# Parallel block: layer norm, causal rotary attention, top-8 expert feed-forward, residual sum

A Trainium2 kernel in raw Bass, and a series of changes to it. Each change is traced through the code, then its result is given.

The kernel normalises 1024 tokens, runs causal attention over four groups of four heads, and sends each token through 8 of 64 experts, adding both results to the input. PE makes scores and projections in PSUM, ACT does the exponentials and many evacuations, DVE does the maxima, routing and sums, and Pool scatters rows into `xd` and gathers results from `yd`. The work of the score maxima is spread by `attention_order` over the steps of the groups, and the expert phase is inserted before group `BEFORE_EXPERTS`. SP moves staged queries, keys, negated maxima, expert weights and rows. Explicit semaphores order all of it, and three slots of `qz` and `kz` are shared by the four groups.

## The inputs

The reference program's inputs, by name, type and shape:

~~~text
L0_attn_x: float32 [1, 1024, 256]
L0_attn_wq: float32 [256, 256]
L0_attn_wk: float32 [256, 256]
L0_attn_wv: float32 [256, 256]
L0_attn_wo: float32 [256, 256]
L0_ffn_gate_weight: float32 [64, 256]
L0_ffn_w_gate: float32 [64, 256, 96]
L0_ffn_w_up: float32 [64, 256, 96]
L0_ffn_w_down: float32 [64, 96, 256]
~~~

## The kernel

This version passes the check below. Parts that the changes do not touch are left out, as marked.

~~~python
from contextlib import ExitStack
import concourse.bass as bass
from concourse import mybir
F32 = mybir.dt.float32
F32R = mybir.dt.float32r
BF16 = mybir.dt.bfloat16
I32 = mybir.dt.int32
U32 = mybir.dt.uint32
ALU = mybir.AluOpType
ACT = mybir.ActivationFunctionType
AX = mybir.AxisListType
P = 128
N = 1024
D = 256
NT = N // P
DC = D // P
H = 16
DK = D // H
HG = 4
G = H // HG
VW = 32
VC = 20
E = 64
K = 8
I = 96
W_ROW = DC * 2 * I
EXTRA = 32
CAP = P + EXTRA
EG = 4
NG = E // EG
SPARE_AT = E * P
SPILL_AT = E * CAP
SPILL_GROUPS = 16
XROWS = SPILL_AT + SPILL_GROUPS * EG * P
FILLED = SPILL_AT + EG * P
GBUFS = 4
FILL = 8 * P
FILLS = -(-FILLED // FILL)
Y_FILL = 6 * P
Y_FILLS = (XROWS - FILLED) // Y_FILL
MASKED = -1.0e30
TAKEN = -3.0e38
EPS = 1e-5
LN_BATCHES = (0, 2, 5, NT)
BOUNDED = "the table is made of experts clamped to E - 1"
B_BANKS, PV_BANK, A_BANKS = (0, 1, 2), 3, (5, 6, 7)
RING, GU_BANKS, EXTRA_BANK = (0, 1, 2), (5, 3), 7
HALF = N // 2
CT = NT // 2
AHEAD = HG * 12
FIRST_STEPS = 6
OUT_START = 12
NEG_LAG = 2
STAGE_DMAS = 5
SLOTS = 3
BEFORE_EXPERTS = 2
def a_units(i):
    width = (i + 1) * P
    return [(0, width)] if width <= 512 else [(0, 512), (512, width - 512)]
def halves(kt):
    return [(max(kt * P, lo), lo + HALF) for lo in (0, HALF) if kt * P < lo + HALF]
def attention_order():
    stream = []
    for g in range(G):
        tiles = list(reversed(range(NT)))
        if g == 0:
            tiles = tiles[CT:] + tiles[:CT]
        for n, i in enumerate(tiles):
            for j in range(HG):
                stream.append((i + 1, [("max", g, i, j, u) for u in range(len(a_units(i)))]))
                if j == NEG_LAG and n == CT:
                    stream.append((0, [("neg", g, tiles[0] // CT)]))
                if j == NEG_LAG and n == 0 and g > 1:
                    stream.append((0, [("neg", g - 1, 0)]))
        if g in (0, G - 1):
            stream.append((0, [("neg", g, tiles[-1] // CT)]))
    group_work = HG * NT * (NT + 1) // 2
    at, taken = {}, 0
    for g in range(-1, G + 1):
        weight = [step + 1 + (step or (NT if g > 0 else 0)) for step in range(NT)]
        for step in range(NT):
            for j in range(HG):
                here = at[(g, step, j)] = []
                if step == 1 and j == HG - 1 and g >= 1:
                    here += [("post", g - 1, q) for q in range(2)]
                if (g, step, j) == (0, 7, 3):
                    here.append(("table",))
# ... lines 88 to 91 left out
                if g < 0:
                    first = HG * CT * (CT + 1) // 2
                    share = first * (j + 1) // HG if step == 0 else \
                        first + (group_work + AHEAD - first) * min(step, FIRST_STEPS) // FIRST_STEPS
                else:
                    share = group_work * (g + 1) + AHEAD + group_work * (
                        sum(weight[:step]) * HG + weight[step] * (j + 1)) // (sum(weight) * HG)
                while stream and (taken < share or stream[0][0] == 0):
                    work, units = stream.pop(0)
# ... lines 101 to 103 left out
def ring_order():
    order = [("x", 0, 0), ("x", 0, 1)]
    for n in range(NG + 1):
        for p in range(2):
            order += [("x", n + 1, p)] if n < NG else []
            order += [("y", n, p)]
    return order
def build(nc, x, cos, sin, w_in, w_out, w_gu, w_down, out):
    ctx = ExitStack()
    with ctx:
        def sb(name, shape, dt=F32):
            return ctx.enter_context(nc.sbuf_tensor(name, shape, dt))
        def sem(name):
            return ctx.enter_context(nc.semaphore(name))
        def dram(name, shape, dt=F32):
            return nc.dram_tensor(name, shape, dt).ap()
        WIN = 3 * D + E
        LUMP = 2 * P
        qk_parts = dram("qk_parts", [2 * D, 2, N])
        xd = dram("expert_rows", [XROWS, D])
        yd = dram("expert_results", [XROWS, D])
        x_sb = sb("x_sb", [P, NT, D])
        rows = sb("rows", [P, NT, D])
# ... lines 127 to 185 left out
        def front_sb(name, shape, dt=F32):
            return front.enter_context(nc.sbuf_tensor(name, shape, dt))
# ... lines 188 to 202 left out
        wdn = [d_first[:, :], probs_flat[:, at[0]:at[0] + at[1]]]
        xe = [x_first[:, :], probs_flat[:, at[0] + at[1]:sum(at)]]
        same = probs_flat[:, sum(at):sum(at) + NT * E].rearrange("p (t e) -> p t e", e=E)
        slot0 = [sb("qz0", [P, 2, HG, HALF], F32R), sb("kz0", [P, 2, HG, HALF], F32R)]
        second = ExitStack()
        slot1 = [second.enter_context(nc.sbuf_tensor(name, [P, 2, HG, HALF], F32R)) for name in ("qz1", "kz1")]
# ... lines 209 to 217 left out
        def hidden_part(n):
            return work[0:I, h_at + n * h_size:h_at + (n + 1) * h_size].rearrange("p (e n) -> p e n", e=2)
# ... lines 220 to 222 left out
        part_hi = third.enter_context(nc.sbuf_tensor("part_hi", [P, 2, 4, LUMP], F32R))
        part_lo = third.enter_context(nc.sbuf_tensor("part_lo", [P, 2, 4, LUMP], F32R))
# ... lines 225 to 228 left out
        ps = ctx.enter_context(nc.psum_tensor("ps", [P, 8, 512], F32))
# ... lines 230 to 261 left out
        s_negd = [[sem(f"negmax_placed{b}{c}") for c in range(2)] for b in range(SLOTS)]
        s_bp = sem("scores_made")
        s_be = sem("probs_ready")
        s_pv = sem("pv_done")
# ... lines 266 to 283 left out
        s_xm = [sem(f"main_rows_loaded{b}") for b in range(2)]
        s_xx = [sem(f"spare_rows_loaded{b}") for b in range(2)]
        s_wg = [sem(f"gate_up_loaded{b}") for b in range(2)]
        s_wd = [sem(f"down_loaded{b}") for b in range(2)]
        s_spill = sem("spill_group_loaded")
        s_X = sem("pair_transposed")
        s_Xx = sem("spare_transposed")
        s_Xe = [sem(f"pair_xT_ready{p}") for p in range(2)]
        s_Xxe = sem("spare_xT_ready")
        s_gu = sem("pair_gate_up")
        s_th = sem("pair_tanh")
        s_sg = sem("pair_silu")
        s_h = sem("pair_hidden")
        s_dn = sem("pair_down")
        s_dnx = sem("spare_down")
        s_ye = sem("pair_result")
        s_yxe = sem("spare_result")
        s_yst = [sem(f"results_stored{b}") for b in range(2)]
        s_yxst = [sem(f"spare_results_stored{b}") for b in range(2)]
        s_ydone = sem("all_results_stored")
        s_g = [sem(f"results_gathered{b}") for b in range(GBUFS)]
        s_w8 = sem("token_weights")
        s_comb = sem("token_tile_combined")
        s_out = sem("stored")
        CONSTS = 11
        CLEARS = (4, 4, 2)
        a_at = attention_order()
        a_order = [unit for units in a_at.values() for unit in units]
        a_no = {unit: n for n, unit in enumerate(a_order)}
        a_before = sum(len(units) for (g, _, _), units in a_at.items() if g < BEFORE_EXPERTS)
        neg_order = [unit[1:] for unit in a_order if unit[0] == "neg"]
        negs_before = sum(unit[0] == "neg" for unit in a_order[:a_before])
        ring = ring_order()
        ring_no = {turn: n for n, turn in enumerate(ring)}
        def a_bank(unit):
            return ps[:, A_BANKS[a_no[unit] % len(A_BANKS)], :]
        b_order = [(g, kt, j, lo) for g in range(G) for kt in reversed(range(NT)) for j in range(HG)
                   for lo, _ in halves(kt)]
        b_numbers = {unit: n for n, unit in enumerate(b_order)}
        def b_no(g, kt, j, lo=None):
            return b_numbers[(g, kt, j, halves(kt)[-1][0] if lo is None else lo)]
        def head_rows(tile, g, j, tile_no, rows_):
            c, t = divmod(tile_no, CT)
            return tile[g % SLOTS][0:rows_, c, j, t * P:(t + 1) * P]
        def ring_bank(kind, n, p):
            turn = ring_no[(kind, n, p)] if n <= NG else 2 * (kind == "y") + p
            return ps[:, RING[turn % len(RING)], :]
        def wait_ring(eng, kind, n, p):
            turn = ring_no[(kind, n, p)] - len(RING)
            if turn >= 0:
                was, m, q = ring[turn]
                eng.wait_ge(s_Xe[q], m + 1) if was == "x" else eng.wait_ge(s_ye, 2 * m + q + 1)
        def gate_up_banks(p):
            return ps[0:I, GU_BANKS[p]:GU_BANKS[p] + 2, :]
        def token_half(tile, c, row=64):
            return tile[row:P, c, :, :].rearrange("p h n -> p (h n)")
        def loop_groups(eng, more, body):
            with eng.Fori(1, SPILL_GROUPS) as s:
                with eng.If(s <= more):
                    body(s)
        def load_more(eng):
            return eng.value_load(steps_i[0:1, 0:1], min_val=0, max_val=SPILL_GROUPS - 1)
        block = ctx.enter_context(nc.Block())
        @block.sync
        def _(sp):
# ... lines 349 to 356 left out
            def store_parts(m):
                for w, (tile, ready) in enumerate(((part_hi, s_hi), (part_lo, s_lo))):
                    sp.wait_ge(ready, 2 * m + 2)
                    sp.dma_start(qk_parts[:, w, :].rearrange("(b p) n -> p b n", p=P)[:, :, m * LUMP:(m + 1) * LUMP],
                                 tile[:, m % 2, :, :].bitcast(F32)).then_inc(s_parts[m % 2], 16)
            def stage(g, c):
                n = slice(c * HALF, (c + 1) * HALF)
                f = D + g * HG * DK
                sp.wait_ge(s_clear[g % SLOTS], CLEARS[g % SLOTS])
                parts = qk_parts[f:f + HG * DK, :, n]
                for r, step, src in ((0, 1, parts), (32, 2, parts[:, 1:2]), (33, 2, parts[:, 0:1])):
                    sp.dma_start(kz[g % SLOTS][r:r // 32 * 32 + 32:step, c, :, :].bitcast(F32),
                                 src.rearrange("(j f) w n -> (f w) j n", j=HG)).then_inc(s_staged[g % SLOTS][c], 16)
                f = g * HG * DK
                for r in (0, 32):
                    sp.dma_start(qz[g % SLOTS][r:r + 2 * DK, c, :, :].bitcast(F32),
                                 qk_parts[f:f + HG * DK, :, n].rearrange("(j f) w n -> (f w) j n", j=HG),
                                 ).then_inc(s_staged[g % SLOTS][c], 16)
            def place_negmax(g, c):
                sp.wait_ge(s_neg, neg_order.index((g, c)) + 1)
                for r, src in ((96, neg_hi), (97, neg_lo)):
                    sp.dma_start(qz[g % SLOTS][r:r + 1, c, :, :].bitcast(F32).rearrange("o h (i q) -> o (h i) q", q=P),
                                 src[:, g % 2, c, :].bitcast(F32)).then_inc(s_negd[g % SLOTS][c], 16)
            for m in range(NT // 2):
                store_parts(m)
                if m == 1:
                    for b in range(2):
                        sp.wait_ge(s_parts[b], 32)
                    stage(0, 0)
            for b in range(2):
                sp.wait_ge(s_parts[b], 64)
            stage(0, 1)
            stage(1, 1)
            stage(1, 0)
            def load_gate_up(n):
                sp.dma_start(wgu[n % 2], w_gu[n].rearrange("p e w -> p (e w)")).then_inc(s_wg[n % 2], 16)
            def load_down(n):
                sp.dma_start(wdn[n % 2][0:I, :], w_down[n].rearrange("i e d -> i (e d)")).then_inc(s_wd[n % 2], 16)
            def main_rows(tensor, first):
                return tensor[first:first + EG * P, :].rearrange("(e p) d -> p e d", p=P)
            def load_rows(n):
                b = n % 2
                sp.dma_start(xe[b][:, 0:EG * D].rearrange("p (e d) -> p e d", d=D),
                             main_rows(xd, n * EG * P)).then_inc(s_xm[b], 16)
                sp.dma_start(xe[b][:, EG * D:(EG + 1) * D],
                             xd[SPARE_AT + n * P:SPARE_AT + (n + 1) * P, :]).then_inc(s_xx[b], 16)
            def stage_last():
                sp.wait_ge(s_bp, b_no(0, 0, HG - 1) + 1)
                stage(3, 1)
                stage(3, 0)
            place_negmax(*neg_order[0])
            load_gate_up(0)
            load_down(0)
            stage(2, 1)
            stage(2, 0)
            place_negmax(*neg_order[1])
            for g, c in neg_order[2:negs_before]:
                if (g, c) == (2, 1):
                    stage_last()
                place_negmax(g, c)
            if (2, 1) not in neg_order[2:negs_before]:
                stage_last()
            sp.wait_ge(s_scat, 16 * NT * K)
            load_rows(0)
            sp.wait_ge(s_pv, BEFORE_EXPERTS * NT)
            load_rows(1)
            load_gate_up(1)
            load_down(1)
            def spill_weights(first):
                _, v = nc.values_load_multi_w_load_instructions(
                    table_gi[0:1, bass.ds(first, 2 * EG)], engines=[mybir.EngineType.SP],
                    min_val=0, max_val=NG - 1, skip_runtime_bounds_check_because=BOUNDED)
                for e in range(EG):
                    n, i = v[2 * e], nc.s_assert_within(v[2 * e + 1], 0, EG - 1,
                                                        skip_runtime_bounds_check_because=BOUNDED)
                    sp.dma_start(wgu[0][:, e * W_ROW:(e + 1) * W_ROW],
                                 w_gu[bass.ds(n, 1), :, bass.ds(i, 1), :].rearrange("a p b w -> (a p) (b w)"),
                                 ).then_inc(s_spill, 16)
                    sp.dma_start(wdn[0][0:I, e * D:(e + 1) * D],
                                 w_down[bass.ds(n, 1), :, bass.ds(i, 1), :].rearrange("a p b w -> (a p) (b w)"),
                                 ).then_inc(s_spill, 16)
            def spill_rows(first):
                sp.dma_start(xe[0][:, 0:EG * D].rearrange("p (e d) -> p e d", d=D),
                             xd[bass.ds(first, EG * P), :].rearrange("(e p) d -> p e d", p=P)).then_inc(s_spill, 16)
            def store_pair(n, p, first):
                sp.wait_ge(s_ye, n * 2 + p + 1)
                b = n % 2 if isinstance(n, int) else 0
                sp.dma_start(yd[bass.ds(first, 2 * P), :].rearrange("(e p) d -> p e d", p=P),
                             y_sb[b][:, p * 2 * D:(p + 1) * 2 * D].rearrange("p (e d) -> p e d", d=D),
                             ).then_inc(s_yst[b], 16)
            def store_spare(n):
                sp.wait_ge(s_yxe, n + 1)
                sp.dma_start(yd[SPARE_AT + n * P:SPARE_AT + (n + 1) * P, :], yx_sb[n % 2]).then_inc(s_yxst[n % 2], 16)
# ... lines 450 to 458 left out
                    load_rows(n + 3)
                if n == 0:
                    sp.wait_ge(s_X, 2)
                    sp.wait_ge(s_Xx, 1)
                    load_rows(2)
                if n == NG - 3:
                    sp.wait_ge(s_table, 1)
                    spill_rows(SPILL_AT)
                store_pair(n, 0, first)
                store_pair(n, 1, first + 2 * P)
                if n < NG:
                    store_spare(n)
                    sp.wait_ge(s_dnx, n + 1)
                if n + 2 < NG:
                    load_down(n + 2)
                if n == NG - 2:
                    spill_weights(0)
            sp.wait_ge(s_yfilled, 16 * Y_FILLS)
            more = load_more(sp)
            def spill_group(s):
                sp.wait_ge(s_yst[0], s * 32 + 16 * NG)
                spill_weights(s * (2 * EG))
                spill_rows(s * (EG * P) + SPILL_AT)
                for p in range(2):
                    store_pair(s + NG, p, s * (EG * P) + (SPILL_AT + p * 2 * P))
            loop_groups(sp, more, spill_group)
            sp.wait_ge(s_yst[0], more * 32 + (16 * NG + 32))
            sp.wait_ge(s_yst[1], 16 * NG)
            for b in range(2):
                sp.wait_ge(s_yxst[b], 16 * (NG // 2))
            sp.sem_inc(s_ydone, 1)
            for g, c in neg_order[negs_before:]:
                place_negmax(g, c)
            for t in range(NT):
                sp.wait_ge(s_res, t // 2 + 1)
                sp.wait_ge(s_comb, t + 1)
                sp.dma_start(out.rearrange("(t p) d -> t p d", p=P)[t], x_sb[:, t, :]).then_inc(s_out, 16)
            sp.wait_ge(s_out, 16 * NT)
        @block.gpsimd
        def _(pool):
            chained = [0]
            def link(ins):
                chained[0] += 1
                ins.then_inc(s_pchain, 1)
                pool.wait_ge(s_pchain, chained[0])
            pool.memset(zero[:, :], 0.0).then_inc(s_zero, 1)
            link(pool.memset(ident[:, :], 0.0))
            pool.affine_select(out=ident[:, :], in_=ident[:, :], compare_op=ALU.not_equal, fill=1.0, base=0,
                               pattern=[[-1, P]], channel_multiplier=1).then_inc(s_ident, 1)
            link(pool.memset(minus_half[:, :], -0.5))
            def spare_keys(b, w):
                pool.memset(token_half(kz[b], w, 0).bitcast(F32), 1.0).then_inc(s_clear[b], 1)
            def spare_queries(b, w):
                pool.memset(token_half(qz[b], w, 0).bitcast(F32), 0.0).then_inc(s_clear[b], 1)
            spare_keys(0, 0)
            for n, (lo, hi) in enumerate(zip(LN_BATCHES, LN_BATCHES[1:])):
                pool.wait_ge(s_var, hi)
                pool.tensor_tensor(rstd[:, lo:hi], var_eps[:, lo:hi], minus_half[:, lo:hi], ALU.pow).then_inc(s_rstd, 1)
                if n == 0:
                    spare_keys(0, 1)
                    pool.memset(ones[:, :], 1.0).then_inc(s_ones, 1)
            def constants(n):
                if n == 0:
# ... lines 522 to 552 left out
                    pool.wait_ge(s_qkT, t - 1)
                pool.tensor_tensor(qk_rot[:, t % 2, :], rope_c[:, t % 2, :], rope_s[:, t % 2, :],
                                   ALU.add).then_inc(s_rot, 1)
                constants(t)
            for w in range(2):
                spare_keys(1, w)
                spare_queries(1, w)
            pool.wait_ge(s_filled, 16 * FILLS)
            for t in range(NT):
                pool.wait_ge(s_sloti, t + 1)
                for k in range(K):
                    pool.indirect_dma_start(xd[:, :], bass.IndirectOffsetOnAxis(ap=slot_i[:, t, k:k + 1], axis=0),
                                            rows[:, t, :], None).then_inc(s_scat, 16)
            pool.wait_ge(s_ydone, 1)
            pool.wait_ge(s_yfilled, 16 * Y_FILLS)
            for t in range(NT):
                if t >= GBUFS:
                    pool.wait_ge(s_comb, t - GBUFS + 1)
                for k in range(K):
                    pool.indirect_dma_start(gathered[t % GBUFS][:, k, :], None, yd[:, :],
                                            bass.IndirectOffsetOnAxis(ap=slot_i[:, t, k:k + 1], axis=0),
                                            ).then_inc(s_g[t % GBUFS], 16)
        @block.scalar
        def _(act):
            act.dma_start(cos_sb[:, :, :], cos).then_inc(s_rope_tab, 16)
            act.dma_start(sin_sb[:, :, :], sin).then_inc(s_rope_tab, 16)
            act.wait_ge(s_zero, 1)
            def zeros(lo, hi, n):
                return zero[lo:hi, :].rearrange("p (a n) -> p a n", a=1).to_broadcast([hi - lo, n, 512])
            def fill(n):
                r = n * FILL
                count = min(FILL, FILLED - r) // (2 * P)
                act.dma_start(xd[r:r + count * 2 * P, :].rearrange("(p a b) d -> p a (b d)", p=P, b=2),
                              zeros(0, P, count)).then_inc(s_filled, 16)
            def fill_results(n):
                r = FILLED + n * Y_FILL
                act.dma_start(yd[r:r + Y_FILL, :].rearrange("(p a b) d -> p a (b d)", p=P, b=2),
                              zeros(0, P, Y_FILL // (2 * P))).then_inc(s_yfilled, 16)
            def spare_queries(b, w):
                act.activation(token_half(qz[b], w).rearrange("p (a n) -> p a n", n=512), zeros(64, P, HG),
                               ACT.Copy).then_inc(s_clear[b], 1)
            spare_queries(0, 0)
            spare_queries(0, 1)
            def xT_out(t):
                act.wait_ge(s_xT, t + 1)
                act.activation(xnT[:, :, t * P:(t + 1) * P],
                               ps[:, t % 2, 0:DC * P].rearrange("p (c n) -> p c n", n=P), ACT.Copy).then_inc(s_xTe, 1)
            def v_out(t):
                act.wait_ge(s_projv, t + 1)
                bank = ps[:, 4 + t % 2, :]
                act.activation(logits[:, t, :], bank[:, D:D + E], ACT.Copy)
                act.activation(v_aug[:, t, :, 0:DK], bank[:, 0:D].rearrange("p (h c) -> p h c", c=DK),
                               ACT.Copy).then_inc(s_vlog, 1)
            def hi_out(t):
                m = t // 2
                act.wait_ge(s_qkT, t + 1)
                if m >= 2:
                    act.wait_ge(s_parts[m % 2], 32 * (m // 2))
                act.activation(part_hi[:, m % 2, :, t % 2 * P:(t % 2 + 1) * P],
                               ps[:, 6 + t % 2, :].rearrange("p (b n) -> p b n", n=P), ACT.Copy).then_inc(s_hi, 1)
            xT_out(0)
            for t in range(NT):
                if t + 1 < NT:
# ... lines 616 to 620 left out
            hi_out(NT - 1)
            for n in range(NT, FILLS):
                fill(n)
            for b in range(2):
# ... lines 625 to 629 left out
            def exps(g, step, j):
# ... lines 631 to 633 left out
                for lo, hi in halves(kt):
                    n = b_no(g, kt, j, lo)
                    act.wait_ge(s_bp, n + 1)
                    act.activation(probs[:, step % 2, j, lo:hi],
                                   ps[:, B_BANKS[n % len(B_BANKS)], lo % HALF:(hi - 1) % HALF + 1],
                                   ACT.Exp, scale=DK ** -0.5).then_inc(s_be, 1)
            def att_out(g):
                act.wait_ge(s_pv, (g + 1) * NT)
                if g >= 1:
                    act.wait_ge(s_ap, a_no[("post", g - 1, 1)] + 1)
                act.activation(att_raw[:, :], ps[:, PV_BANK:PV_BANK + 2, :].rearrange("p a b -> p (a b)"),
                               ACT.Copy).then_inc(s_acc, 1)
            def tanh(n, p, width):
                act.wait_ge(s_gu, n * 2 + p + 1)
                act.activation(th[p][:, :, 0:width], gate_up_banks(p)[:, :, 0:width], ACT.Tanh,
                               scale=0.5).then_inc(s_th, 1)
            def xT_pair(n):
                act.wait_ge(s_X, n * 2 + 1)
                if isinstance(n, int) and n >= 2:
                    act.wait_ge(s_gu, 2 * n - 3)
                act.activation(xT[n % 2 if isinstance(n, int) else 0][:, 0:2, :, 0:P],
                               ring_bank("x", n if isinstance(n, int) else NG + 1, 0)
                               .rearrange("p (e c n) -> p e c n", e=2, c=DC), ACT.Copy).then_inc(s_Xe[0], 1)
            def result(n, p):
                b = n % 2 if isinstance(n, int) else 0
                act.wait_ge(s_dn, n * 2 + p + 1)
                if isinstance(n, int) and n >= 2:
                    act.wait_ge(s_yst[b], 32 * (n // 2))
                act.activation(y_sb[b][:, p * 2 * D:(p + 1) * 2 * D],
                               ring_bank("y", n if isinstance(n, int) else NG + 1, p), ACT.Copy).then_inc(s_ye, 1)
            def spare_result(n):
                act.wait_ge(s_dnx, n + 1)
                if n >= 2:
                    act.wait_ge(s_yxst[n % 2], 16 * (n // 2))
                act.activation(yx_sb[n % 2], ps[:, EXTRA_BANK, D:2 * D], ACT.Copy).then_inc(s_yxe, 1)
# ... lines 669 to 682 left out
                def spill_group(s):
                    xT_pair(s + NG)
                    for p in range(2):
                        tanh(s + NG, p, P)
                    for p in range(2):
                        result(s + NG, p)
                loop_groups(act, more, spill_group)
            for g in range(G):
                if g == BEFORE_EXPERTS:
                    att_out(g - 1)
                    experts()
                for step in range(NT):
# ... lines 695 to 700 left out
                    if g == 0 and step == 0:
                        act.wait_ge(s_d, 1)
                        act.activation(weight_map[:, :, :], weight_map[:, :, :], ACT.Exp).then_inc(s_e, 1)
                    if g > 0 and step == 0 and g != BEFORE_EXPERTS:
                        att_out(g - 1)
            att_out(G - 1)
# ... lines 707 to 710 left out
        def _(pe):
            def x_transpose(t):
                pe.wait_ge(s_xn, t + 1)
                if t >= 2:
                    pe.wait_ge(s_xTe, t - 1)
                for c in range(DC):
                    last = pe.transpose(ps[:, t % 2, c * P:(c + 1) * P], rows[:, t, c * P:(c + 1) * P], ident[:, :])
                last.then_inc(s_xT, 1)
# ... lines 719 to 765 left out
            pe.wait_ge(s_lo, NT)
            def a_free(unit):
                n = a_no[unit]
                if n >= len(A_BANKS):
                    pe.wait_ge(s_ad, n - len(A_BANKS) + 1)
                return a_bank(unit)
            def max_scores(g, i, j, u):
                lo, width = a_units(i)[u]
# ... lines 774 to 780 left out
            def neg_transpose(g, c):
                bank = a_free(("neg", g, c))
                if c == 1:
                    pe.wait_ge(s_mx, g + 1)
# ... lines 785 to 788 left out
            def scores(g, kt, j):
                for lo, hi in halves(kt):
                    n = b_no(g, kt, j, lo)
                    if n >= len(B_BANKS):
                        pe.wait_ge(s_be, n - len(B_BANKS) + 1)
# ... lines 794 to 797 left out
                    if lo == kt * P:
                        last = pe.matmul(bank[:, a:a + P], ident_b[:, :], mask_kq[:, :], start=False, stop=True,
                                         skip_group_check=True)
                    last.then_inc(s_bp, 1)
            def pv(g, step, half):
                kt = NT - 1 - step
                if half == 0:
                    pe.wait_ge(s_be, b_no(g, kt, HG - 1) + 1)
                    if step == 0:
                        if g >= 1:
# ... lines 808 to 827 left out
            def spread_columns():
                bank = a_free(("table",))
                pe.wait_ge(s_ones, 1)
                pe.wait_ge(s_spread, 1)
                pe.matmul(bank[:, 0:2 * P], ones[:, :], spread[:, :, :].rearrange("p a b -> p (a b)"),
                          start=True, stop=True).then_inc(s_ap, 1)
            def att_transpose(t):
                bank = a_free(("att", t))
                pe.wait_ge(s_att, 4)
                pe.transpose(bank[:, 0:P], att[:, t, 0:P], ident[:, :]).then_inc(s_ap, 1)
            def out_first(t):
                bank = a_free(("out", t))
                pe.wait_ge(s_ad, a_no[("att", t)] + 1)
                pe.matmul(bank[:, 0:D], attT_first[:, t * P:(t + 1) * P], w_out_sb[:, 0, :],
                          start=True, stop=True).then_inc(s_ap, 1)
# ... lines 843 to 850 left out
            def transpose_pair(n, p):
                if p == 0 and n < NG:
                    pe.wait_ge(s_xm[n % 2], 16 * (n // 2 + 1))
                if p == 0 and n == NG:
                    pe.wait_ge(s_spill, 16 * (2 * EG + 1))
                wait_ring(pe, "x", n, p)
                pair_rows(n, p)
# ... lines 858 to 865 left out
            def gate_up(n, p, width):
                b = n % 2 if isinstance(n, int) else 0
                pe.wait_ge(s_Xe[p], n + 1)
                if width > P and p == 0:
                    pe.wait_ge(s_Xxe, n + 1)
                    pe.wait_ge(s_wg[b], 16 * (n // 2 + 1))
                if not (isinstance(n, int) and n == 0):
                    pe.wait_ge(s_h, n * 2 + (p - 1))
                for e in range(2):
# ... lines 875 to 889 left out
            def spare_down(n):
                pe.wait_ge(s_Xxe, min(n + 2, NG))
                for e in range(EG):
                    last = pe.matmul(ps[EXTRA * e:EXTRA * (e + 1), EXTRA_BANK, D:2 * D], hh[e // 2][:, e % 2, P:CAP],
                                     wdn[n % 2][0:I, e * D:(e + 1) * D], start=True, stop=True, skip_group_check=True)
                last.then_inc(s_dnx, 1)
            def experts():
                pe.wait_ge(s_ad, a_before)
                transpose_pair(0, 0)
                transpose_pair(0, 1)
                transpose_spare(0)
                pe.wait_ge(s_acc, BEFORE_EXPERTS)
                for n in range(NG + 1):
                    width = CAP if n < NG else P
# ... lines 904 to 931 left out
                pe.wait_ge(s_yxe, NG)
            make = {"max": max_scores, "neg": neg_transpose, "post": post, "table": spread_columns,
                    "att": att_transpose, "out": out_first}
            for g in range(-1, G + 1):
                if g == BEFORE_EXPERTS:
                    for half in range(2):
                        pv(g - 1, NT - 1, half)
                    experts()
                for step in range(NT):
# ... lines 941 to 947 left out
                    for j in range(HG):
# ... lines 949 to 952 left out
                        if j % 2 == 1 and 0 <= g < G and step >= 1:
                            pv(g, step - 1, j // 2)
                        if j % 2 == 1 and g >= 1 and g != BEFORE_EXPERTS and step == 0:
                            pv(g - 1, NT - 1, j // 2)
            for q in range(2):
# ... lines 958 to 968 left out
        def _(dve):
            chained = [0]
            def link(ins):
                chained[0] += 1
                ins.then_inc(s_vchain, 1)
                dve.wait_ge(s_vchain, chained[0])
            def measure(t):
                dve.wait_ge(s_x[t], 16)
                link(dve.bn_stats(stats[:, t, :], x_sb[:, t, :]))
                link(dve.bn_aggr(moments[:, t, :], stats[:, t, :]))
                dve.tensor_scalar(var_eps[:, t:t + 1], moments[:, t, 1:2], EPS, None, ALU.add).then_inc(s_var, 1)
            def normalise(t):
                dve.wait_ge(s_rstd, sum(t >= border for border in LN_BATCHES))
                dve.tensor_scalar(rows[:, t, :], x_sb[:, t, :], moments[:, t, 0:1], rstd[:, t:t + 1],
                                  ALU.subtract, ALU.mult).then_inc(s_xn, 1)
# ... lines 984 to 989 left out
                def table(tab):
                    return tab[:, t, :].rearrange("p (a c) -> p a c", a=1).to_broadcast([P, heads, DK])
# ... lines 992 to 1004 left out
            def top(t):
                dve.wait_ge(s_vlog, t + 1)
                dve.max(top_v[:, t, :], logits[:, t, :]).then_inc(s_top, 1)
            def replace(t):
                dve.wait_ge(s_top, t + 1)
                dve.match_replace(slot_map[:, t, :], top_v[:, t, :], logits[:, t, :], TAKEN).then_inc(s_rep, 1)
# ... lines 1011 to 1030 left out
            def by_expert(vector):
                return vector[:, :].rearrange("p (a e) -> p a e", a=1).to_broadcast([P, NT, E])
# ... lines 1033 to 1064 left out
            def weights():
                dve.wait_ge(s_e, 1)
                link(dve.tensor_tensor(weight_map[:, :, :], weight_map[:, :, :], chosen[:, :, :], ALU.mult))
                link(dve.tensor_reduce(top_s[:, :], weight_map[:, :, :], AX.X, ALU.add))
                link(dve.reciprocal(top_r[:, :], top_s[:, :]))
# ... lines 1070 to 1078 left out
            def spill_steps():
                link(dve.tensor_scalar(steps_n[:, 0:1], t_end[:, E - 1:E], 1.0, float(EG - 1), ALU.max, ALU.add))
                link(dve.tensor_scalar(steps_n[:, 1:2], steps_n[:, 0:1], EG.bit_length() - 1, None, ALU.arith_shift_right))
                link(dve.tensor_scalar(steps_f[:, :], steps_n[:, 1:2], -1.0, None, ALU.add))
                link(dve.tensor_copy(steps_i[:, :], steps_f[:, :]))
            def spill_experts():
                link(dve.tensor_scalar(is_le[:, :], t_end[:, :], part[:, 0:1], None, ALU.is_le))
                link(dve.tensor_reduce(col[:, 0:1], is_le[:, :], AX.X, ALU.add))
                link(dve.tensor_scalar(col_i[:, 0:1], col[:, 0:1], float(E - 1), None, ALU.min))
                link(dve.tensor_scalar(col_i[:, 1:2], col_i[:, 0:1], EG.bit_length() - 1, None, ALU.arith_shift_right))
                link(dve.tensor_scalar(col_i[:, 2:3], col_i[:, 0:1], EG - 1, None, ALU.bitwise_and))
# ... lines 1090 to 1101 left out
            def use_max(g, i, j, u):
                unit = ("max", g, i, j, u)
                lo, width = a_units(i)[u]
                bank = a_bank(unit)[:, 0:width]
                dve.wait_ge(s_ap, a_no[unit] + 1)
                if lo + width == (i + 1) * P:
                    dve.tensor_tensor_reduce(bank, bank, mask_qk[:, HALF - width:HALF], 1.0, TAKEN, ALU.add, ALU.max,
# ... lines 1109 to 1111 left out
                if (i, j, u) == (CT, HG - 1, len(a_units(i)) - 1):
                    dve.wait_ge(s_ad, a_no[unit] + 1)
                    dve.tensor_tensor(mx[:, g % 2, 1, :, :], mx[:, g % 2, 1, :, :], mx_low[:, g % 2, :, :],
                                      ALU.max).then_inc(s_mx, 1)
            def use_neg(g, c):
                unit = ("neg", g, c)
                dve.wait_ge(s_ap, a_no[unit] + 1)
                bank = a_bank(unit)[0:HG * CT, 0:P]
                link(dve.tensor_scalar(neg_hi[:, g % 2, c, :], bank, -1.0, None, ALU.mult))
                dve.scalar_tensor_tensor(neg_lo[:, g % 2, c, :], bank, -1.0, neg_hi[:, g % 2, c, :].bitcast(F32),
                                         ALU.mult, ALU.subtract).then_inc(s_neg, 1)
                dve.wait_ge(s_neg, neg_order.index((g, c)) + 1)
                dve.sem_inc(s_ad, 1)
            def use_post(g, q):
                unit = ("post", g, q)
                dve.wait_ge(s_ap, a_no[unit] + 1)
                bank = a_bank(unit).rearrange("p (t h c) -> p t h c", h=HG, c=VW)
                link(dve.reciprocal(rec[:, :, :].rearrange("p t (h a) -> p t h a", a=1), bank[:, :, :, DK:DK + 1]))
                dve.tensor_tensor(
# ... lines 1131 to 1136 left out
            def use_att(t):
                unit = ("att", t)
                if t == 0:
                    dve.wait_ge(s_scat, 16 * NT * K)
                dve.wait_ge(s_ap, a_no[unit] + 1)
                dve.tensor_copy(attT_first[:, t * P:(t + 1) * P], a_bank(unit)[:, 0:P]).then_inc(s_ad, 1)
            def use_out(t):
                unit = ("out", t)
                dve.wait_ge(s_ap, a_no[unit] + 1)
                dve.tensor_tensor(x_sb[:, t, :], a_bank(unit)[:, 0:D], x_sb[:, t, :], ALU.add).then_inc(s_ad, 1)
            def hidden(n, p, width):
                dve.wait_ge(s_th, n * 2 + p + 1)
# ... lines 1149 to 1165 left out
            def xT_spare(n):
                dve.wait_ge(s_Xx, n + 1)
                if n >= 2:
                    dve.wait_ge(s_gu, 2 * n - 2)
                dve.tensor_copy(xT[n % 2][:, :, :, P:CAP].rearrange("p e c n -> p c e n"),
                                ps[:, EXTRA_BANK, 0:D].rearrange("p (c e n) -> p c e n", c=DC, e=EG)).then_inc(s_Xxe, 1)
# ... lines 1172 to 1174 left out
                for n in range(NG + 1):
                    width = CAP if n < NG else P
                    hidden(n, 0, width)
                    hidden(n, 1, width)
                    if n + 1 < NG:
                        xT_spare(n + 1)
                    if n < NG:
                        xT_pair(n + 1)
                    if 2 <= n < 2 + K:
                        weights_of_rank(n - 2)
                dve.wait_ge(s_table, 1)
                more = load_more(dve)
                def spill_group(s):
                    xT_pair(s + NG)
                    for p in range(2):
                        hidden(s + NG, p, P)
                loop_groups(dve, more, spill_group)
            combined = [0]
            def combine(t):
                dve.wait_ge(s_g[t % GBUFS], 16 * K * (t // GBUFS + 1))
                if t == 0:
                    dve.wait_ge(s_w8, 1)
                for k in range(K):
                    last = dve.scalar_tensor_tensor(x_sb[:, t, :], gathered[t % GBUFS][:, k, :], w_tok[:, t, k:k + 1],
                                                    x_sb[:, t, :], ALU.mult, ALU.add)
                    if k < K - 1:
                        link(last)
                last.then_inc(s_comb, 1)
                combined[0] += 1
                dve.wait_ge(s_comb, combined[0])
            spill_at = {3: spill_steps, 5: spill_experts}
            combine_at = {(2, 4): 0, (2, 6): 1, (3, 0): 2, (3, 2): 3}
            use = {"att": use_att, "out": use_out, "table": tables, "max": use_max, "neg": use_neg, "post": use_post}
            for g in range(-1, G + 1):
                if g == BEFORE_EXPERTS:
                    experts()
                for step in range(NT):
                    for j in range(HG):
                        for kind, *what in a_at[(g, step, j)]:
                            use[kind](*what)
                    if g == 0 and step == 1:
                        weights()
                    if g == 0 and step in spill_at:
                        spill_at[step]()
                    if (g, step) in combine_at:
                        combine(combine_at[(g, step)])
            dve.wait_ge(s_ad, len(a_order))
            for m in range(NT // 2):
                dve.wait_ge(s_op, m + 1)
                two = x_sb[:, 2 * m:2 * m + 2, :].rearrange("p t d -> p (t d)")
                dve.tensor_tensor(two, ps[:, 2 + m, :], two, ALU.add).then_inc(s_res, 1)
            dve.wait_ge(s_res, NT // 2)
            for t in range(len(combine_at), NT):
                combine(t)
def kernel(**inputs):
    import numpy as np
    import concourse.bacc as bacc
    from concourse.bass_utils import run_bass_kernel_spmd
    f32 = np.float32
    inv = (f32(10000.0) ** (-(np.arange(0, DK, 2, dtype=f32) / f32(DK)))).astype(f32)
    ang = (np.arange(N, dtype=f32)[:, None] * inv).astype(f32)
    cos = np.repeat(np.cos(ang), 2, axis=1).astype(f32)
    sin = np.repeat(np.sin(ang), 2, axis=1).astype(f32) * np.tile(np.array([-1, 1], f32), DK // 2)
    def by_tile(a):
        return np.ascontiguousarray(a.reshape(NT, P, DK).transpose(1, 0, 2))
# ... lines 1240 to 1250 left out
    args = [nc.dram_tensor(k, v.shape, mybir.dt.from_np(v.dtype), kind="ExternalInput").ap() for k, v in arrays.items()]
    out = nc.dram_tensor("out", (N, D), F32, kind="ExternalOutput").ap()
# ... lines 1253 to 1256 left out
~~~

## The check

Each version is built for the chip and then run in the instruction-level simulator with its race detector on. The run must end, and the outputs must be finite and agree with the reference within bounds. A version can fail by a data race (a PSUM bank conflict among them), a semaphore race, a deadlock, NaN or inf, wrong values, a read of memory that it has not written, or a refusal by the build. The simulator fills memory that was never written with NaN and refuses most reads of bytes that still belong to an earlier tile.

## Change 1, to the kernel above

~~~diff
--- before.py
+++ after.py
@@ -35,7 +35,7 @@
 FILLED = SPILL_AT + EG * P
 GBUFS = 4
 FILL = 8 * P
-FILLS = -(-FILLED // FILL)
+FILLS = -(-XROWS // FILL)
 Y_FILL = 6 * P
 Y_FILLS = (XROWS - FILLED) // Y_FILL
 MASKED = -1.0e30
@@ -312,7 +312,6 @@
         a_no = {unit: n for n, unit in enumerate(a_order)}
         a_before = sum(len(units) for (g, _, _), units in a_at.items() if g < BEFORE_EXPERTS)
         neg_order = [unit[1:] for unit in a_order if unit[0] == "neg"]
-        negs_before = sum(unit[0] == "neg" for unit in a_order[:a_before])
         ring = ring_order()
         ring_no = {turn: n for n, turn in enumerate(ring)}
         def a_bank(unit):
@@ -410,12 +409,12 @@
             stage(2, 1)
             stage(2, 0)
             place_negmax(*neg_order[1])
-            for g, c in neg_order[2:negs_before]:
+            for g, c in neg_order[2:6]:
                 if (g, c) == (2, 1):
-                    stage_last()
+                    sp.wait_ge(s_bp, b_no(0, 0, HG - 1) + 1)
+                    stage(3, 1)
+                    stage(3, 0)
                 place_negmax(g, c)
-            if (2, 1) not in neg_order[2:negs_before]:
-                stage_last()
             sp.wait_ge(s_scat, 16 * NT * K)
             load_rows(0)
             sp.wait_ge(s_pv, BEFORE_EXPERTS * NT)
@@ -487,7 +486,7 @@
             for b in range(2):
                 sp.wait_ge(s_yxst[b], 16 * (NG // 2))
             sp.sem_inc(s_ydone, 1)
-            for g, c in neg_order[negs_before:]:
+            for g, c in neg_order[6:]:
                 place_negmax(g, c)
             for t in range(NT):
                 sp.wait_ge(s_res, t // 2 + 1)
@@ -581,7 +580,7 @@
                 return zero[lo:hi, :].rearrange("p (a n) -> p a n", a=1).to_broadcast([hi - lo, n, 512])
             def fill(n):
                 r = n * FILL
-                count = min(FILL, FILLED - r) // (2 * P)
+                count = min(FILL, XROWS - r) // (2 * P)
                 act.dma_start(xd[r:r + count * 2 * P, :].rearrange("(p a b) d -> p a (b d)", p=P, b=2),
                               zeros(0, P, count)).then_inc(s_filled, 16)
             def fill_results(n):
~~~

The change makes `fill` zero all `XROWS` rows of `xd`, writes the sync queue's split of `neg_order` as the constant 6, and puts the body of `stage_last` inside the loop. Two things are to be checked: whether `neg_order[2:6]` holds exactly the remaining maxima made before `experts()`, with `(2, 1)` among them, and whether the `FILLS` transfers stay inside `xd` and all complete before the scatter.

`attention_order` queues the maxima as (0, 0), (0, 1), (1, 1), (1, 0), (2, 1), (2, 0), (3, 1), (3, 0). A group is worth `group_work` = 144, and the share at the end of group 1 is 288 + 48 + 144 = 480. (2, 0) follows work 432 + 24 = 456, and (3, 1) follows 432 + 104 + 12 = 548. With `BEFORE_EXPERTS` at 2, six maxima come before `experts()`, and `neg_order[2:6]` is (1, 1), (1, 0), (2, 1), (2, 0). (2, 1) occurs once, so `stage(3, 1)` and `stage(3, 0)` are issued once, and SP awaits no more than six counts of `s_neg` before `load_rows(0)`.

`XROWS` is 18432, so `FILLS` is 18. The last `fill` starts at row 17408 with count 4 and ends exactly at the end of `xd`. `for n in range(NT, FILLS):` issues ten transfers instead of three, and `pool.wait_ge(s_filled, 16 * FILLS)` asks for 288 instead of 176: seven transfers, 112 counts. By the Trainium skill's page "DMA: Bandwidth & Descriptors" the full count means that all data has landed, so every scatter follows every zero.

Verdict: it passes the check.

Result: the version passed the check.

## Change 2, on top of change 1

~~~diff
--- before.py
+++ after.py
@@ -35,7 +35,7 @@
 FILLED = SPILL_AT + EG * P
 GBUFS = 4
 FILL = 8 * P
-FILLS = -(-XROWS // FILL)
+FILLS = -(-FILLED // FILL)
 Y_FILL = 6 * P
 Y_FILLS = (XROWS - FILLED) // Y_FILL
 MASKED = -1.0e30
@@ -312,6 +312,7 @@
         a_no = {unit: n for n, unit in enumerate(a_order)}
         a_before = sum(len(units) for (g, _, _), units in a_at.items() if g < BEFORE_EXPERTS)
         neg_order = [unit[1:] for unit in a_order if unit[0] == "neg"]
+        negs_before = sum(unit[0] == "neg" for unit in a_order[:a_before])
         ring = ring_order()
         ring_no = {turn: n for n, turn in enumerate(ring)}
         def a_bank(unit):
@@ -486,7 +487,7 @@
             for b in range(2):
                 sp.wait_ge(s_yxst[b], 16 * (NG // 2))
             sp.sem_inc(s_ydone, 1)
-            for g, c in neg_order[6:]:
+            for g, c in neg_order[negs_before:]:
                 place_negmax(g, c)
             for t in range(NT):
                 sp.wait_ge(s_res, t // 2 + 1)
@@ -580,7 +581,7 @@
                 return zero[lo:hi, :].rearrange("p (a n) -> p a n", a=1).to_broadcast([hi - lo, n, 512])
             def fill(n):
                 r = n * FILL
-                count = min(FILL, XROWS - r) // (2 * P)
+                count = min(FILL, FILLED - r) // (2 * P)
                 act.dma_start(xd[r:r + count * 2 * P, :].rearrange("(p a b) d -> p a (b d)", p=P, b=2),
                               zeros(0, P, count)).then_inc(s_filled, 16)
             def fill_results(n):
@@ -1202,7 +1203,7 @@
                 combined[0] += 1
                 dve.wait_ge(s_comb, combined[0])
             spill_at = {3: spill_steps, 5: spill_experts}
-            combine_at = {(2, 4): 0, (2, 6): 1, (3, 0): 2, (3, 2): 3}
+            combine_at = {}
             use = {"att": use_att, "out": use_out, "table": tables, "max": use_max, "neg": use_neg, "post": use_post}
             for g in range(-1, G + 1):
                 if g == BEFORE_EXPERTS:
~~~

The change fills `xd` only to `FILLED` again, starts the later `place_negmax` loop at `negs_before` while the earlier one keeps `[2:6]`, and empties `combine_at`. Two things are to be checked: whether the two slices of `neg_order` together place each maximum exactly once, and whether `s_g` and `s_comb` let all eight tiles be gathered and combined after the wait on `s_res`.

`neg_order` has eight entries, two per group. The share at the end of group 1 is 288 + 48 + 144 = 480; the sixth entry, (2, 0), follows work 456 and the seventh, (3, 1), follows work 548. With `BEFORE_EXPERTS` at 2, `negs_before` is 6. SP places entries 0 and 1 singly, entries 2 to 5 through `neg_order[2:6]`, and entries 6 and 7 through `neg_order[negs_before:]`. Each maximum is placed once.

With `combine_at` empty, `range(len(combine_at), NT)` covers tiles 0 to 7. SP raises `s_ydone` after the expert phase, and Pool then gathers tiles 0 to 3 with no wait on `s_comb`. `combine(0)` needs 8 * 16 = 128 on `s_g[0]`; its last operation raises `s_comb` to 1, which lets tile 4 refill buffer 0 and take `s_g[0]` to the 256 that `combine(4)` awaits. Tiles 5 to 7 follow on `s_comb` 2 to 4.

`FILLS` is 11 again. The last `fill` covers rows 10240 to 10751, the group that `spill_rows(SPILL_AT)` reads, and the kernel above has this same bound.

Verdict: it passes the check.

Result: the version passed the check.

## Change 3, to the kernel above

~~~diff
--- before.py
+++ after.py
@@ -53,7 +53,7 @@
 NEG_LAG = 2
 STAGE_DMAS = 5
 SLOTS = 3
-BEFORE_EXPERTS = 2
+BEFORE_EXPERTS = 3
 def a_units(i):
     width = (i + 1) * P
     return [(0, width)] if width <= 512 else [(0, 512), (512, width - 512)]
@@ -581,7 +581,7 @@
                 return zero[lo:hi, :].rearrange("p (a n) -> p a n", a=1).to_broadcast([hi - lo, n, 512])
             def fill(n):
                 r = n * FILL
-                count = min(FILL, FILLED - r) // (2 * P)
+                count = min(FILL, XROWS - r) // (2 * P)
                 act.dma_start(xd[r:r + count * 2 * P, :].rearrange("(p a b) d -> p a (b d)", p=P, b=2),
                               zeros(0, P, count)).then_inc(s_filled, 16)
             def fill_results(n):
@@ -1203,7 +1203,7 @@
                 combined[0] += 1
                 dve.wait_ge(s_comb, combined[0])
             spill_at = {3: spill_steps, 5: spill_experts}
-            combine_at = {(2, 4): 0, (2, 6): 1, (3, 0): 2, (3, 2): 3}
+            combine_at = {}
             use = {"att": use_att, "out": use_out, "table": tables, "max": use_max, "neg": use_neg, "post": use_post}
             for g in range(-1, G + 1):
                 if g == BEFORE_EXPERTS:
~~~

The change runs the expert phase after three attention groups, bounds the count in `fill` by `XROWS` with `FILLS` unchanged, and empties `combine_at`. Two things are to be checked: whether every `s_neg` count awaited in `neg_order[2:negs_before]` is reached without the expert phase, and whether the last `fill` stays inside `xd` and completes before the scatter.

The stream holds 4 * 144 = 576 units of work, and the share at the end of group 2 is 432 + 48 + 144 = 624. The stream is therefore empty before g = 3, `negs_before` is 8, and DVE runs all eight `use_neg` calls ahead of `experts()`. SP stages group 3 at (2, 1), behind the `s_bp` wait for group 0's scores, then places (2, 1) and (2, 0), which group 2's scores need, and only then awaits counts 7 and 8 of `s_neg`. None of this needs `load_rows`. `neg_order[8:]` is empty, so nothing is placed twice.

`FILLS` is 11. The last `fill` has r = 10240 and count min(1024, 8192) // 256 = 4, so it ends at row 11264 of 18432. Pool awaits 176 = 11 * 16 before the first scatter.

`s_acc` reaches 3 through `att_out(0)`, `att_out(1)` and `att_out(2)`, the last called by ACT just before its `experts()`. With `combine_at` empty, DVE awaits no gather in group 2; `combine(0)` follows the wait on `s_res`, long after the expert phase that `s_ydone` reports.

Verdict: it passes the check.

Result: the version passed the check.

## Change 4, to the kernel above

~~~diff
--- before.py
+++ after.py
@@ -1203,7 +1203,7 @@
                 combined[0] += 1
                 dve.wait_ge(s_comb, combined[0])
             spill_at = {3: spill_steps, 5: spill_experts}
-            combine_at = {(2, 4): 0, (2, 6): 1, (3, 0): 2, (3, 2): 3}
+            combine_at = {}
             use = {"att": use_att, "out": use_out, "table": tables, "max": use_max, "neg": use_neg, "post": use_post}
             for g in range(-1, G + 1):
                 if g == BEFORE_EXPERTS:
~~~

The change empties `combine_at`, so that all eight tiles are combined in the final loop, after the wait on `s_res`. Two things are to be checked: whether nothing that the vector engine awaits before that loop depends on `s_comb`, and whether the `GBUFS` buffers of `gathered` are refilled in step with `s_comb` and `s_g` for all eight tiles.

Outside `combine` itself, two loops of the printed code wait on `s_comb`. One is Pool's gather loop, the last code of that queue, which stops at tile 4 for `s_comb` >= 1 after 32 gathers; the scatters that raise `s_scat` stand ahead of it. The other is SP's loop of stores, behind `sp.sem_inc(s_ydone, 1)` and behind the last `place_negmax`. DVE awaits `s_ad`, `s_op` and `s_res` before its final loop: it raises `s_ad` and `s_res` itself, and the negated maxima that PE needs are placed ahead of the stores. No circle passes through `s_comb`.

Tiles t and t + 4 share a buffer and a semaphore of `s_g`. Eight gathers add 128, and `combine(t)` awaits 128 * (t // 4 + 1). The refill for t + 4 waits for `s_comb` >= t + 1, which the last read of the buffer raises, so no count of the second round can mix into the first.

`range(len(combine_at), NT)` is 0 to 7. The waits on `len(a_order)` and `s_res` complete the writes of `x_sb` first, and `link` orders the eight sums of a tile, a fence that the Trainium skill's page "VectorE: DVE Perf Modes" requires.

Verdict: it passes the check.

Result: the version passed the check.
